# A change to a kernel

A Trainium2 kernel in raw Bass. Each change is traced through the code before it is run; then its result is given, and at the end why.

## The inputs

From the reference program:

~~~python
kernel_name = 'mk_lm_tower_d2_tok_ids512_r4_a0b03f'
~~~

The reference program's inputs, by name, type and shape:

~~~text
x: int32 [4, 512]
itok_BS_0_4999: int32 [4, 512]
fside_BS_numeric_value: float32 [4, 512]
mask_BS_i1_0: int32 [4, 512]
L0_tok_event_table: float32 [5000, 128]
L0_tok_value_table: float32 [1250, 128]
L0_tok_w1: float32 [1, 64]
L0_tok_b1: float32 [64]
L0_tok_w2: float32 [64, 128]
L0_tok_b2: float32 [128]
L0_attn_Wq: float32 [128, 128]
L0_attn_bq: float32 [128]
L0_attn_Wk: float32 [128, 128]
L0_attn_bk: float32 [128]
L0_attn_Wv: float32 [128, 128]
L0_attn_bv: float32 [128]
L0_attn_Wo: float32 [128, 128]
L0_attn_bo: float32 [128]
L0_ffn_Wq: float32 [128, 1024]
L0_ffn_bq: float32 [1024]
L0_ffn_keys: float32 [8, 2, 64, 64]
L0_ffn_w_down: float32 [4096, 128]
L0_ffn_w_up: float32 [4096, 128]
L1_attn_w_q: float32 [128, 512]
L1_attn_w_k: float32 [128, 512]
L1_attn_w_v: float32 [128, 512]
L1_attn_w_out: float32 [512, 128]
L1_attn_b_out: float32 [128]
L1_ffn_gate_weight: float32 [128, 16]
L1_ffn_w1: float32 [16, 128, 128]
L1_ffn_b1: float32 [16, 128]
L1_ffn_w2: float32 [16, 128, 128]
L1_ffn_b2: float32 [16, 128]
~~~

## The kernel

This version passes the check below. Parts that the changes do not touch are left out, as marked.

~~~python
import concourse.bass as bass
from concourse import mybir
from contextlib import ExitStack
def tower(nc, x_idx, val_idx, num_rows, mask_idx, event_table, value_table, tok_w1, tok_b1, tok_w2b2,
          a0_wqkv, a0_bqkv, a0_wo, a0_bo, pk_wqT, pk_bq, pk_keys, pk_down, pk_up,
          a1_wq, a1_wk, a1_wv, a1_wo, a1_bo, moe_gate, moe_w1, moe_b1, moe_w2, moe_b2, out):
    F32, F16, F32R = mybir.dt.float32, mybir.dt.float16, mybir.dt.float32r
    I32, U32, U16 = mybir.dt.int32, mybir.dt.uint32, mybir.dt.uint16
    ALU, ACT, AX = mybir.AluOpType, mybir.ActivationFunctionType, mybir.AxisListType
    ds = bass.ds
    P = 128
    B, S, D = 4, 512, 128
    TPB = S // P
    NT = B * TPB
    EPS = 1e-5
    HD = tok_w1.shape[0]
    H = 8
    UNITS = H * TPB
    DH0 = D // H
    AUG = 32
    HPG = P // AUG
    DH1 = 64
    NK, TOP = 64, 8
    HK = H * TOP
    NU, NV = 128, 32
    HALF = P // 2
    GT = 16
    GP = HALF // GT
    T2 = HALF // 2
    P_UNIT = 1024.0
    NG = NV // 4
    IG = 4
    NE, CAP = 16, S // 16 * 2
    EP = 32
    EMB = (0, 4, 5, 6)
    VD, VP = GP - 1, GP + 1
    LOGITS = (0, 1, 6)
    GATED = 9
    with ExitStack() as ctx:
        def sb(name, shape, dt=F32):
            return ctx.enter_context(nc.sbuf_tensor(name, shape, dt))
        def sem(name):
            return ctx.enter_context(nc.semaphore(name))
        bank = [ctx.enter_context(nc.psum_tensor(f"bank{i}", [P, 512], F32))[:, :] for i in range(2)]
        quad = ctx.enter_context(nc.psum_tensor("quad", [P, 4, 512], F32))
        bank += [quad[:, i, :] for i in range(4)]
        bank += [ctx.enter_context(nc.psum_tensor(f"bank{i}", [P, 512], F32))[:, :] for i in (6, 7)]
# ... lines 48 to 53 left out
        def h_tile(t):
            return h[:, ds(t * D, D)]
        stats = sb("stats", [P, TPB, 6])
        mv = sb("mv", [P, TPB, 2])
        veps = sb("veps", [P, TPB])
        rstd = sb("rstd", [P, TPB])
        xn = sb("xn", [P, TPB, D])
# ... lines 61 to 75 left out
        class Scope:
            def __init__(self):
                self.stack = ExitStack()
            def sb(self, name, shape, dt=F32):
                return self.stack.enter_context(nc.sbuf_tensor(name, shape, dt))
            def close(self):
                self.stack.close()
        class AttentionMemory:
            def __init__(self, n, sc, k_parts):
                self.qT = sc.sb(n + "_qT", [P, H, S], F32R)
                self.kT = sc.sb(n + "_kT", [P, k_parts, H, S], F32R)
                self.v = sc.sb(n + "_v", [P, TPB, H, P], F32R)
                self.eT = sc.sb(n + "_eT", [P, 2, 2, TPB, S], F32R)
                self.e = sc.sb(n + "_e", [P, 3, S])
                self.en = sc.sb(n + "_en", [P, 3, S])
                self.negmax = sc.sb(n + "_negmax", [P, 4])
                self.rowsum = sc.sb(n + "_rowsum", [P, 4])
                self.rrec = sc.sb(n + "_rrec", [P, 4])
# ... lines 94 to 116 left out
        sC = Scope()
# ... lines 118 to 134 left out
        i8 = sC.sb("i8", [P, H, 2, TOP], U32)
        i8e = sC.sb("i8e", [P, 2, TOP, H, TOP], F16)
        g_sb = sC.sb("g_sb", [P, 3, GT * NV])
        pair_s = sC.sb("pair_s", [P, H, TOP, TOP])
        b8 = sC.sb("b8", [P, H, TOP])
        bi = sC.sb("bi", [P, H, TOP], U16)
        bab = sC.sb("bab", [P, 2, HK], U16)
        ext = sC.sb("ext", [P, 2, TOP, HK], F16)
        ij = sC.sb("ij", [P, 2, HK], F16)
        jhi = sC.sb("jhi", [P, HK], F16)
        uvp = sC.sb("uvp", [P, 4, 2, HK], F16)
        p32 = sC.sb("p32", [P, HK])
        pe_ = sC.sb("pe_", [P, H, TOP])
        pz = sC.sb("pz", [P, 2, H])
        uv = sC.sb("uv", [P, 2, 2, HALF], F16)
        psp = sC.sb("psp", [P, 2, T2, 2, 2, 2], F16)
        sC.close()
        def weigh_args(t, c, k, weights):
            tok = slice(c * GT + k * GT // 2, c * GT + (k + 1) * GT // 2)
            return (vals.rearrange("p v (q t) -> p v q t", q=2)[:, :, :, tok],
                    relu_in_t[:, t % 2].rearrange("p v (q t) -> p v q t", q=2)[:, :, :, tok],
                    weights.rearrange("p (t q v) -> p v q t", q=2, v=NV), ALU.mult)
        def xnT_tile(t):
            return xnT[:, (t % TPB) * P:(t % TPB + 1) * P]
# ... lines 159 to 191 left out
            def __init__(self, n):
                self.var = sem(n + "_var_ready")
                self.rstd = sem(n + "_rstd_ready")
                self.xn = sem(n + "_xn_ready")
                self.ps = sem(n + "_xnT_in_psum")
                self.sb = sem(n + "_xnT_in_sbuf")
        lnB, lnC, lnD, lnE = LN("lnB"), LN("lnC"), LN("lnD"), LN("lnE")
# ... lines 199 to 219 left out
        augT_ps, augT_act, augT_dve = sem("augT_in_psum"), sem("augT_by_act"), sem("augT_by_dve")
        p1_ps, p1_hi, p1_lo = sem("proj1_in_psum"), sem("proj1_hi"), sem("proj1_lo")
        bq_b, kw_ps, kw_sb, kb_lo = sem("bq_spread"), sem("keyw_in_psum"), sem("keyw_in_sbuf"), sem("keyb_lo")
        kb_zero = sem("keyb_cleared")
        sc_ps, sc_sb, idx_rdy, i8e_rdy = sem("scores_in_psum"), sem("scores_in_sbuf"), sem("first_indices"), sem("indices_expanded")
        best, pexp, uvp_rdy = sem("best_ready"), sem("pexp"), sem("uvp_ready")
        uvpT_ps, uvpT_sb, onehot = sem("uvpT_in_psum"), sem("uvpT_in_sbuf"), sem("onehot_ready")
        g_ps, g_cp, vals_rdy, vals_pool = sem("g_in_psum"), sem("g_copied"), sem("vals_ready"), sem("vals_by_pool")
        in_ps, relu_rdy = sem("inner_in_psum"), sem("relu_ready")
        ffn_ps, ffn_add = sem("ffn_in_psum"), sem("ffn_added")
        lg_ps, lg_exp_in, lg_exp, aff_rdy = sem("gate_in_psum"), sem("gate_exp_in"), sem("gate_exp"), sem("aff_ready")
        affT_ps, affT_sb, gT_rdy, gN_ps, gN_rdy = sem("affT_in_psum"), sem("affT_in_sbuf"), sem("gT_ready"), sem("gN_in_psum"), sem("gN_ready")
        hid_ps, hid_sb, y_ps, y_add, b2_ps = sem("hid_in_psum"), sem("hid_ready"), sem("y_in_psum"), sem("y_added"), sem("b2_in_psum")
# ... lines 233 to 236 left out
        def _(sp):
# ... lines 238 to 255 left out
            sp.dma_start(wu_t[:], pk_up).then_inc(ld_exp, 16)
            sp.wait_ge(a0.add, B)
            sp.dma_start(vals_t[:, 0:1024], pk_wqT).then_inc(ld_pk, 16)
            sp.dma_start(vals_t[:, 1024:2048], pk_keys).then_inc(ld_pk, 16)
            sp.wait_ge(relu_rdy, NT * NV // IG)
            sp.dma_start(wq1, a1_wq).then_inc(ld_a1, 16)
            sp.dma_start(wk1, a1_wk).then_inc(ld_a1, 16)
            sp.dma_start(wv1, a1_wv).then_inc(ld_a1, 16)
            sp.wait_ge(ffn_add, NT)
            sp.dma_start(wo1[:], a1_wo.rearrange("p (h d) -> p h d", h=H)).then_inc(ld_wo1, 16)
            sp.dma_start(w1_flat, moe_w1).then_inc(ld_moe, 16)
# ... lines 267 to 273 left out
        def _(pool):
# ... lines 275 to 281 left out
            def gather(b):
                for t in range(b * TPB, (b + 1) * TPB):
                    for rows, idx, table in ((ev_rows, idx_e, event_table), (vv_rows, idx_v, value_table)):
                        nc.gpsimd.indirect_dma_start(
                            out=rows[:, t * D:(t + 1) * D], out_offset=None, in_=table,
                            in_offset=bass.IndirectOffsetOnAxis(ap=idx[:, t:t + 1].bitcast(U32), axis=0)).then_inc(gath[b], 16)
            pool.wait_ge(ld_idx, 32)
            gather(0)
            gather(1)
            def rstd_step(ln, i, n):
                pool.wait_ge(ln.var, i + 1)
                nc.gpsimd.tensor_tensor(rstd[:, 0:n], veps[:, 0:n], mhalf[:, 0:n], ALU.pow).then_inc(ln.rstd, 1)
            def normalise(a, b):
                m = a.mem
                for s in range(UNITS):
                    pool.wait_ge(a.rc, b * UNITS + s + 1)
                    if s >= 3:
                        pool.wait_ge(a.tr, b * UNITS + s - 2)
                    nc.gpsimd.tensor_tensor(m.en[:, s % 3, :], m.e[:, s % 3, :],
                                            m.rrec[:, s % 4:s % 4 + 1].to_broadcast([P, S]),
                                            ALU.mult).then_inc(a.nr, 1)
            def powers0(b):
                rstd_step(lnB, b, TPB)
                if isinstance(b, int) and b == 0:
                    gather(2)
                    gather(3)
                pool.wait_ge(sig2, b + 1)
                nc.gpsimd.tensor_tensor(st0[:, 2], st0[:, 1], phalf[:].rearrange("p (j h) -> p j h", j=TPB),
                                        ALU.pow).then_inc(sigma, 1)
# ... lines 311 to 314 left out
            normalise(a0, B - 1)
            pool.wait_ge(a0.add, B)
            nc.gpsimd.iota(iota_u[:], [[1, NU], [0, 2]], base=0, channel_multiplier=0,
                           allow_small_or_imprecise_dtypes=True)
# ... lines 319 to 321 left out
            nc.gpsimd.memset(psp[:], 0.0)
            nc.gpsimd.memset(ones_r[:].bitcast(F32), 1.0).then_inc(consts, 1)
            def weigh_second(t):
                for n, (c, k, slot) in enumerate(((0, 0, 2), (0, 1, 0), (1, 1, 1), (2, 1, 0), (3, 1, 1))):
                    pool.wait_ge(g_cp, t * VP + n + 1)
                    if n == 0:
                        pool.wait_ge(relu_rdy, (t + 1) * NG)
                    nc.gpsimd.tensor_tensor(*weigh_args(t, c, k, g_sb[:, slot, :])).then_inc(vals_pool, 1)
            rstd_step(lnC, 0, TPB)
            for t in range(NT):
                weigh_second(t)
                if t % TPB == 0 and t // TPB + 1 < B:
                    rstd_step(lnC, t // TPB + 1, TPB)
            rstd_step(lnD, 0, TPB)
            with pool.Fori(0, B - 1) as b:
                normalise(a1, b)
                rstd_step(lnD, b + 1, TPB)
            normalise(a1, B - 1)
            with pool.Fori(0, B) as b:
                rstd_step(lnE, b, TPB)
        @block.scalar
        def _(act):
            def copy_xnT(ln, i, n=S, src=None, dst=None):
                act.wait_ge(ln.ps, i + 1)
                nc.scalar.copy(xnT[:, 0:n] if dst is None else dst,
                               bank[7][:, 0:n]).then_inc(ln.sb, 1)
            def attention(a, b, next_ln=None):
                m = a.mem
                def exp(s):
                    act.wait_ge(a.mx, b * UNITS + s + 1)
                    if s >= 3:
                        act.wait_ge(a.nr, b * UNITS + s - 2)
                    nc.scalar.activation(m.e[:, s % 3, :], bank[LOGITS[s % 3]][:, :], ACT.Exp,
                                         bias=m.negmax[:, s % 4:s % 4 + 1],
                                         accum_out=m.rowsum[:, s % 4:s % 4 + 1]).then_inc(a.ex, 1)
                def expT_hi(s):
                    hd, j = s // TPB, s % TPB
                    act.wait_ge(a.tr, b * UNITS + s + 1)
                    if j == 0 and hd >= 2:
                        act.wait_ge(a.pv, b * UNITS + TPB * (hd - 1))
                    nc.scalar.copy(m.eT[:, hd % 2, 0, :, j * P:(j + 1) * P],
                                   bank[2 + s % 2].rearrange("p (c n) -> p c n", c=TPB)).then_inc(a.hi, 1)
                def outT(g):
                    act.wait_ge(a.pv, b * UNITS + TPB * a.group * (g + 1))
                    nc.scalar.copy(a.oT[:, g, :], bank[4 + g % 2]).then_inc(a.ots, 1)
                for s in range(UNITS + 9):
                    if s < UNITS:
# ... lines 369 to 380 left out
            def heads0(b):
# ... lines 382 to 388 left out
                act.wait_ge(k_aug_rdy, b + 1)
                nc.scalar.copy(k_st[:, :, :, 0, :].bitcast(F32R), k_aug[:].unsqueeze(2).to_broadcast([P, TPB * H, 2, AUG])).then_inc(st_hi, 1)
                act.wait_ge(v_zero, 1)
                for a in range(HPG):
# ... lines 393 to 395 left out
                for n in range(H):
                    act.wait_ge(augT_ps, b * 2 * H + n + 1)
                    nc.scalar.copy(mB.kT[:, 0, n, :], bank[n % 4][:, :]).then_inc(augT_act, 1)
                    if n == 3:
                        act.wait_ge(nf, b + 1)
                        nc.scalar.activation(st0[:, 6], st0[:, 5], ACT.Exp, scale=-1.0).then_inc(enf, 1)
                act.wait_ge(aug, b + 1)
                nc.scalar.copy(q_st[:, :, 0:2, :].bitcast(F32R), q_aug[:].unsqueeze(2).to_broadcast([P, TPB * H, 2, AUG])).then_inc(st_hi, 1)
                for n in range(0, H, 2):
                    act.wait_ge(augT_ps, b * 2 * H + H + n + 1)
                    nc.scalar.copy(mB.qT[:, n, :], bank[n % 4][:, :]).then_inc(augT_act, 1)
            copy_xnT(lnB, 0)
            heads0(0)
# ... lines 409 to 412 left out
            for n in range(2):
                act.wait_ge(kw_ps, n + 1)
                nc.scalar.copy(keyw[:, n * 512:(n + 1) * 512], bank[n][:, :]).then_inc(kw_sb, 1)
            act.wait_ge(kb_zero, 1)
            for n in range(2):
                act.wait_ge(kw_ps, n + 3)
                nc.scalar.copy(keyb[0:1, n * 512:(n + 1) * 512], bank[2 + n][0:1, :]).then_inc(kw_sb, 1)
            def copy_xnT_tile(t):
                copy_xnT(lnC, t, P, dst=xnT_tile(t))
            def copy_scores(t):
                if t >= 2:
                    act.wait_ge(idx_rdy, t - 1)
                for q in range(2):
                    act.wait_ge(sc_ps, t * 2 + q + 1)
                    nc.scalar.copy(sc[:, t % 2, 4 * q:4 * q + 4].rearrange("p h a n -> p (h a n)"),
                                   bank[q][:, :]).then_inc(sc_sb, 1)
            def relu_inner(t, first, last):
                if first == 0 and t >= 2:
                    act.wait_ge(vals_rdy, (t - 1) * VD)
                    act.wait_ge(vals_pool, (t - 1) * VP)
                for g in range(first, last):
                    act.wait_ge(in_ps, t * NG + g + 1)
                    nc.scalar.activation(relu_in_t[:, t % 2, IG * g:IG * g + IG, :],
                                         bank[g % 2][:, :].rearrange("p (v t) -> p v t", v=IG),
                                         ACT.Relu, scale=1.0 / P_UNIT).then_inc(relu_rdy, 1)
            def expand_indices(t):
                act.wait_ge(idx_rdy, t + 1)
                if t:
                    act.wait_ge(uvp_rdy, t)
                for s in range(2):
                    last = nc.scalar.copy(i8e[:, s], i8[:, :, s, :].rearrange("p h a -> p a h")
                                          .unsqueeze(3).to_broadcast([P, TOP, H, TOP]))
                last.then_inc(i8e_rdy, 1)
            def softmax_exp(t):
                act.wait_ge(best, t + 1)
                nc.scalar.activation(pe_[:], pe_[:], ACT.Exp).then_inc(pexp, 1)
            def copy_uvpT(t):
                act.wait_ge(uvpT_ps, t + 1)
                if t >= 2:
                    act.wait_ge(onehot, (t - 1) * GP)
                for q in range(2):
                    rows = slice(q * HALF, (q + 1) * HALF)
                    src = uvpT16[rows, :, q * HALF:(q + 1) * HALF]
                    nc.scalar.copy(uv[rows, t % 2], src[:, 0:2])
                    last = nc.scalar.copy(psp[rows, t % 2, :, :, q, :].rearrange("p t k a -> p k t a"),
                                          src[:, 2:4].rearrange("p k (t a) -> p k t a", a=2))
                last.then_inc(uvpT_sb, 1)
            def copy_weights(t, first, last):
                for c in range(first, last):
                    act.wait_ge(g_ps, t * GP + c + 1)
                    if c == 0:
                        nc.scalar.copy(g_sb[:, 2, :], quad[:, 0, :]).then_inc(g_cp, 1)
                    if c >= 2:
                        act.wait_ge(vals_pool, t * VP + c)
                    nc.scalar.copy(g_sb[:, c % 2, :], quad[:, 2 * (c % 2) + 1, :]).then_inc(g_cp, 1)
            copy_xnT_tile(0)
            copy_scores(0)
# ... lines 470 to 480 left out
            for t in range(NT):
                copy_weights(t, 0, 2)
                if t + 3 < NT:
                    copy_xnT_tile(t + 3)
                    copy_scores(t + 3)
                copy_weights(t, 2, GP)
                if t + 1 < NT:
                    relu_inner(t + 1, 0, 2)
                if t + 2 < NT:
                    expand_indices(t + 2)
                if t + 1 < NT:
                    relu_inner(t + 1, 2, 4)
                if t + 2 < NT:
                    softmax_exp(t + 2)
                if t + 1 < NT:
                    relu_inner(t + 1, 4, NG)
                if t + 2 < NT:
                    copy_uvpT(t + 2)
            def heads1(b):
                for n in range(2 * H + TPB):
                    act.wait_ge(p1_ps, b * (2 * H + TPB) + n + 1)
                    src = bank[n % 4][:, :]
                    if n < H:
                        nc.scalar.mul(mD.qT[:, n, :], src, a1.scale).then_inc(p1_hi, 1)
                    elif n < 2 * H:
                        nc.scalar.copy(mD.kT[:, 0, n - H, :], src).then_inc(p1_hi, 1)
                    else:
                        nc.scalar.copy(mD.v[:, n - 2 * H, :, 0:DH1],
                                       src.rearrange("p (h d) -> p h d", h=H)).then_inc(p1_hi, 1)
# ... lines 510 to 515 left out
            for b in range(B):
                act.wait_ge(lnE.ps, b + 1)
                nc.scalar.copy(xnT[:], bank[7][:, :])
                nc.scalar.copy(xnT_all[:, b * S:(b + 1) * S], bank[7][:, :]).then_inc(lnE.sb, 1)
            act.wait_ge(lg_exp_in, 1)
            nc.scalar.activation(logit, logit, ACT.Exp).then_inc(lg_exp, 1)
            def gelu(b, e):
                act.wait_ge(hid_ps, b * NE + e + 1)
                if isinstance(b, int) and b == 0 and e < 2:
                    pass
                else:
                    act.wait_ge(y_ps, b * NE + e - 1)
                nc.scalar.activation(hidT[:, e % 2, :], bank[e % 2][:, :], ACT.Gelu_apprx_tanh,
                                     bias=b1e[:, e:e + 1]).then_inc(hid_sb, 1)
            def keep_y0(e):
                act.wait_ge(y_ps, e + 1)
                nc.scalar.copy(y0[:, e, :], bank[2 + e % 2]).then_inc(y0_sb, 1)
            gelu(0, 0)
            act.wait_ge(affT_ps, 1)
            nc.scalar.copy(affT, bank[7][:, :]).then_inc(affT_sb, 1)
            for e in range(1, NE):
                gelu(0, e)
                keep_y0(e - 1)
                if e == GATED + 1:
                    act.wait_ge(gN_ps, 1)
                    nc.scalar.copy(gN, bank[6][:, :]).then_inc(gN_rdy, 1)
            keep_y0(NE - 1)
            with act.Fori(1, B) as b:
# ... lines 544 to 546 left out
        def _(dve):
            V = nc.vector
            def ln_stats(ln, first, n):
                for j in range(n):
                    V.bn_stats(stats[:, j, :], h_tile(first + j))
                dve.drain()
                for j in range(n):
                    V.bn_aggr(mv[:, j, :], stats[:, j, :])
                dve.drain()
                V.tensor_scalar(veps[:, 0:n], mv[:, 0:n, 1], EPS, None, ALU.add).then_inc(ln.var, 1)
            def ln_scale(ln, i, first, n):
                if ln is lnE and i:
                    dve.wait_ge(ln.ps, i)
                dve.wait_ge(ln.rstd, i + 1)
                for j in range(n):
                    last = V.tensor_scalar(xn[:, j, :], h_tile(first + j), mv[:, j, 0:1], rstd[:, j:j + 1],
                                           ALU.subtract, ALU.mult)
                last.then_inc(ln.xn, 1)
            def layer_norm(ln, i, first, n):
                ln_stats(ln, first, n)
                ln_scale(ln, i, first, n)
            def attention(a, b, next_ln=None):
                m = a.mem
                def rowmax(s):
                    dve.wait_ge(a.qk, b * UNITS + s + 1)
                    V.tensor_reduce(m.negmax[:, s % 4:s % 4 + 1], bank[LOGITS[s % 3]][:, :], AX.X, ALU.max,
                                    negate=True).then_inc(a.mx, 1)
                def invert(s):
                    dve.wait_ge(a.ex, b * UNITS + s + 1)
                    if s >= 4:
                        dve.wait_ge(a.nr, b * UNITS + s - 3)
                    V.reciprocal(m.rrec[:, s % 4:s % 4 + 1], m.rowsum[:, s % 4:s % 4 + 1]).then_inc(a.rc, 1)
                def expT_lo(s):
                    hd, j = s // TPB, s % TPB
                    dve.wait_ge(a.hi, b * UNITS + s + 1)
                    part = m.eT[:, hd % 2, :, :, j * P:(j + 1) * P]
                    V.tensor_tensor(part[:, 1], bank[2 + s % 2].rearrange("p (c n) -> p c n", c=TPB),
                                    part[:, 0].bitcast(F32), ALU.subtract).then_inc(a.lo, 1)
# ... lines 585 to 595 left out
            def residual(a, b):
                dve.wait_ge(a.proj, b + 1)
                V.tensor_tensor(h[:, ds(b * S, S)], h[:, ds(b * S, S)], bank[6], ALU.add).then_inc(a.add, 1)
# ... lines 599 to 607 left out
            def embed(b):
                span = slice(b * S, (b + 1) * S)
                dve.wait_ge(emb_ps, b + 1)
                V.tensor_tensor(h[:, span].rearrange("p (j d) -> p j d", j=TPB),
                                bank[EMB[b]][:, :].rearrange("p (j d) -> p j d", j=TPB),
                                mask_f[:, b * TPB:(b + 1) * TPB].unsqueeze(2).to_broadcast([P, TPB, D]), ALU.mult)
                dve.wait_ge(gath[b], 16 * 2 * TPB)
                V.tensor_tensor(ev_rows[:, span], ev_rows[:, span], vv_rows[:, span], ALU.add)
                dve.drain()
                V.tensor_tensor(h[:, span], h[:, span], ev_rows[:, span], ALU.add).then_inc(h_ready, 1)
                dve.drain()
            def heads0(b, before=None):
                def wide(s):
                    return st0[:, s].unsqueeze(3).to_broadcast([P, TPB, H, DH0])
# ... lines 622 to 661 left out
                dve.drain()
                V.tensor_tensor(st0[:, 5], st0[:, 3], st0[:, 4], ALU.mult).then_inc(nf, 1)
                dve.wait_ge(enf, b + 1)
                V.tensor_scalar(st0[:, 7], st0[:, 6], 1.0, None, ALU.add)
# ... lines 666 to 673 left out
                dve.drain()
                V.engine_nop().then_inc(aug, 1)
                dve.wait_ge(st_hi, 2 * b + 2)
                V.tensor_tensor(q_st[:, :, 2:4, :].bitcast(F32R), q_aug[:].unsqueeze(2).to_broadcast([P, TPB * H, 2, AUG]),
                                q_st[:, :, 0:2, :], ALU.subtract).then_inc(st_lo, 1)
                for n in range(1, H, 2):
                    dve.wait_ge(augT_ps, b * 2 * H + H + n + 1)
# ... lines 681 to 690 left out
            dve.wait_ge(ld_pk, 48)
            V.tensor_copy(bqb_s, bq_s[:].unsqueeze(2).to_broadcast([P, H, P])).then_inc(bq_b, 1)
            def half_max(t):
                dve.wait_ge(sc_sb, 2 * t + 2)
                for n in range(2 * H):
                    V.max(m8[:, n // 2, n % 2, :], sc[:, t % 2, n // 2, n % 2, :])
                dve.drain()
            def half_index(t, q):
                if q == 0 and t:
                    dve.wait_ge(i8e_rdy, t)
                for n in range(q * H, q * H + H):
                    last = V.max_index(i8[:, n // 2, n % 2, :], m8[:, n // 2, n % 2, :], sc[:, t % 2, n // 2, n % 2, :])
                if q:
                    last.then_inc(idx_rdy, 1)
            def pair_scores():
                V.tensor_tensor(pair_s[:], m8[:, :, 0, :].unsqueeze(3).to_broadcast([P, H, TOP, TOP]),
                                m8[:, :, 1, :].unsqueeze(2).to_broadcast([P, H, TOP, TOP]), ALU.add)
                dve.drain()
            def pair_best():
                for n in range(H):
                    V.max(b8[:, n, :], pair_s[:, n].rearrange("p a b -> p (a b)"))
                dve.drain()
                V.tensor_tensor(pe_[:], b8[:], b8[:, :, 0:1].to_broadcast([P, H, TOP]),
                                ALU.subtract).then_inc(best, 1)
                for n in range(H):
                    V.max_index(bi[:, n, :], b8[:, n, :], pair_s[:, n].rearrange("p a b -> p (a b)"))
                dve.drain()
            def expert_numbers(t):
                both = [P, 2, HK]
                flat = bi[:].rearrange("p h k -> p (h k)")
                V.tensor_scalar(bab[:, 1], flat, TOP - 1, None, ALU.bitwise_and)
                V.tensor_scalar(bab[:, 0], flat, 3, None, ALU.logical_shift_right)
                dve.wait_ge(pexp, t + 1)
                V.tensor_reduce(pz[:, 0], pe_[:], AX.X, ALU.add)
                dve.drain()
                V.tensor_tensor(ext[:], bab[:].unsqueeze(2).to_broadcast([P, 2, TOP, HK]),
                                iota8[:].unsqueeze(1).to_broadcast([P, 2, TOP, HK]), ALU.is_equal)
                V.reciprocal(pz[:, 1], pz[:, 0])
                dve.drain()
                dve.wait_ge(i8e_rdy, t + 1)
                V.tensor_tensor(ext[:], ext[:], i8e[:].rearrange("p s a h k -> p s a (h k)"), ALU.mult)
                V.scalar_tensor_tensor(p32[:].rearrange("p (h k) -> p h k", h=H), pe_[:], P_UNIT,
                                       pz[:, 1].unsqueeze(2).to_broadcast([P, H, TOP]), ALU.mult, ALU.mult)
                dve.drain()
                V.tensor_tensor(ext[:, :, 0:4], ext[:, :, 0:4], ext[:, :, 4:8], ALU.add)
                if t:
                    dve.wait_ge(uvpT_ps, t)
                V.tensor_copy(uvp[:, 2], p32[:].unsqueeze(1).to_broadcast(both))
                dve.drain()
                V.tensor_tensor(ext[:, :, 0:2], ext[:, :, 0:2], ext[:, :, 2:4], ALU.add)
                V.tensor_tensor(uvp[:, 3], p32[:].unsqueeze(1).to_broadcast(both), uvp[:, 2], ALU.subtract)
                dve.drain()
                V.tensor_tensor(ij[:], ext[:, :, 0], ext[:, :, 1], ALU.add)
                dve.drain()
                V.tensor_scalar(jhi[:], ij[:, 1], float(NV), None, ALU.is_ge)
                dve.drain()
                V.scalar_tensor_tensor(uvp[:, 0], ij[:, 0:1].to_broadcast(both), 2.0,
                                       jhi[:].unsqueeze(1).to_broadcast(both), ALU.mult, ALU.add)
                V.scalar_tensor_tensor(uvp[:, 1], jhi[:].unsqueeze(1).to_broadcast(both), -float(NV),
                                       ij[:, 1:2].to_broadcast(both), ALU.mult, ALU.add).then_inc(uvp_rdy, 1)
            def token_pairs(row, n, values):
                return row.rearrange("p (t a) -> p t a", a=2).unsqueeze(2).to_broadcast([P, n, values, 2])
            def one_hots(t):
                dve.wait_ge(uvpT_sb, t + 1)
                V.tensor_tensor(one_v[:], iota_u[:, 0:NV].unsqueeze(1).to_broadcast([P, T2, NV, 2]),
                                token_pairs(uv[:, t % 2, 1], T2, NV), ALU.is_equal)
                dve.drain()
                V.tensor_tensor(w_v[:].rearrange("p t k q v a -> p t (k q) v a"),
                                one_v[:].unsqueeze(2).to_broadcast([P, T2, 4, NV, 2]),
                                psp[:, t % 2].rearrange("p t k q a -> p t (k q) a").unsqueeze(3).to_broadcast([P, T2, 4, NV, 2]),
                                ALU.mult)
                n = GT // 2
                for c in range(GP):
                    V.tensor_tensor(one_u[:, c * n:(c + 1) * n], iota_u[:].unsqueeze(1).to_broadcast([P, n, NU, 2]),
                                    token_pairs(uv[:, t % 2, 0, c * GT:(c + 1) * GT], n, NU),
                                    ALU.is_equal).then_inc(onehot, 1)
            def weigh(t, c):
                dve.wait_ge(g_ps, t * GP + c + 1)
                if c == 1:
                    dve.wait_ge(relu_rdy, (t + 1) * NG)
                V.tensor_tensor(*weigh_args(t, c, 0, quad[:, 2 * (c % 2), :])).then_inc(vals_rdy, 1)
            def ffn_residual(t):
                dve.wait_ge(ffn_ps, t + 1)
                V.tensor_tensor(h_tile(t), h_tile(t), bank[6][:, 0:D], ALU.add).then_inc(ffn_add, 1)
            V.memset(keyb[:].bitcast(F32), 0.0).then_inc(kb_zero, 1)
            for n in range(2):
                dve.wait_ge(kw_sb, n + 3)
                cols = slice(n * 512, (n + 1) * 512)
                V.tensor_tensor(keyb[32:33, cols], bank[2 + n][0:1, :], keyb[0:1, cols].bitcast(F32),
                                ALU.subtract).then_inc(kb_lo, 1)
            layer_norm(lnC, 0, 0, TPB)
            dve.wait_ge(consts, 2)
            for t in range(2):
                half_max(t)
                half_index(t, 0)
                half_index(t, 1)
                pair_scores()
                pair_best()
                expert_numbers(t)
            for t in range(NT):
                one_hots(t)
                if t:
                    ffn_residual(t - 1)
                ahead = t + 2 < NT
# ... lines 795 to 801 left out
                weigh(t, 2)
                if ahead:
                    half_index(t + 2, 1)
                    pair_scores()
                weigh(t, 3)
                if ahead:
                    pair_best()
                    expert_numbers(t + 2)
                if t % TPB == 0 and t // TPB + 1 < B:
                    dve.wait_ge(lnC.ps, t + TPB)
                    ln_scale(lnC, t // TPB + 1, t + TPB, TPB)
            ffn_residual(NT - 1)
            dve.drain()
            def heads1(b, before=None):
                for n in range(2 * H + TPB):
                    if n == 2 * H and before is not None:
                        residual(a1, before)
                    dve.wait_ge(p1_hi, b * (2 * H + TPB) + n + 1)
                    src = bank[n % 4][:, :]
                    if n < H:
                        half = mD.qT[DH1:P, n, :]
                        V.scalar_tensor_tensor(half, src[DH1:P, :], a1.scale, half.bitcast(F32),
                                               ALU.mult, ALU.subtract).then_inc(p1_lo, 1)
                    elif n < 2 * H:
                        V.tensor_tensor(mD.kT[:, 1, n - H, :], src, mD.kT[:, 0, n - H, :].bitcast(F32),
                                        ALU.subtract).then_inc(p1_lo, 1)
                    else:
                        part = mD.v[:, n - 2 * H, :, :]
                        V.tensor_tensor(part[:, :, DH1:P], src.rearrange("p (h d) -> p h d", h=H),
                                        part[:, :, 0:DH1].bitcast(F32), ALU.subtract).then_inc(p1_lo, 1)
            layer_norm(lnD, 0, 0, TPB)
            heads1(0)
# ... lines 834 to 848 left out
            V.tensor_tensor(l3, l3, rmax[:, 0].unsqueeze(2).to_broadcast([P, NT, NE]),
                            ALU.subtract).then_inc(lg_exp_in, 1)
            dve.wait_ge(lg_exp, 1)
            V.tensor_reduce(rmax[:, 0], l3, AX.X, ALU.add)
# ... lines 853 to 855 left out
            V.tensor_tensor(aff.rearrange("p j b e -> p (j b) e")[:, :, 0:NE], l3,
                            rmax[:, 1].unsqueeze(2).to_broadcast([P, NT, NE]), ALU.mult).then_inc(aff_rdy, 1)
            dve.wait_ge(affT_sb, 1)
            for r in range(CAP // 8):
# ... lines 860 to 873 left out
            def add_y0(e):
                for j in range(TPB):
                    last = V.scalar_tensor_tensor(h[:, j * D:(j + 1) * D], y0[:, e, j * D:(j + 1) * D],
                                                  gN[:, j * P + e:j * P + e + 1], h[:, j * D:(j + 1) * D],
                                                  ALU.mult, ALU.add)
                return last
# ... lines 880 to 902 left out
        def _(pe):
            mm, tp = nc.tensor.matmul, nc.tensor.transpose
            def transpose_xn(ln, i, n=TPB):
                pe.wait_ge(ln.xn, i + 1)
                for j in range(n):
                    last = tp(bank[7][:, j * P:(j + 1) * P], xn[:, j, :], ident[:])
                last.then_inc(ln.ps, 1)
            def attention(a, b, logits, next_ln=None):
                m = a.mem
                def expT(s):
                    pe.wait_ge(a.nr, b * UNITS + s + 1)
                    if s >= 2:
                        pe.wait_ge(a.lo, b * UNITS + s - 1)
                    for c in range(TPB):
                        last = tp(bank[2 + s % 2][:, c * P:(c + 1) * P], m.en[:, s % 3, c * P:(c + 1) * P], ident[:])
                    last.then_inc(a.tr, 1)
                def pv(s):
                    hd, c = s // TPB, s % TPB
                    g = hd // a.group
                    if c == 0:
                        pe.wait_ge(a.lo, b * UNITS + TPB * (hd + 1))
                    if s % (TPB * a.group) == 0 and g >= 2:
                        pe.wait_ge(a.ots, b * a.groups + g - 1)
                    for part in range(2):
                        last = mm(bank[4 + g % 2], m.v[:, c, hd, :], m.eT[:, hd % 2, part, c, :],
                                  start=(hd % a.group == 0 and c == 0 and part == 0),
                                  stop=(hd % a.group == a.group - 1 and c == TPB - 1 and part == 1))
                    last.then_inc(a.pv, 1)
# ... lines 931 to 941 left out
            def project(a, b, wo, bo):
                pe.wait_ge(a.ots, b * a.groups + a.groups)
                for j in range(TPB):
                    dst = bank[6][:, j * D:(j + 1) * D]
                    for g in range(a.groups):
                        mm(dst, a.oT[:, g, j * P:(j + 1) * P], wo(g), start=(g == 0), stop=False)
                    last = mm(dst, ones[0:1, :], bo, start=False, stop=True)
                last.then_inc(a.proj, 1)
# ... lines 950 to 958 left out
            def logits0(s):
                hd, j = s // TPB, s % TPB
                mm(bank[LOGITS[s % 3]][:, :], mB.qT[:, hd, j * P:(j + 1) * P], mB.kT[:, 0, hd, :],
                   start=True, stop=True).then_inc(a0.qk, 1)
            def project0(b):
                project(a0, b, lambda g: wo0[:, g, :], bo0[:])
            def heads0(b, before=None):
# ... lines 966 to 971 left out
                for n in range(2 * H):
                    if n % H == 0:
                        pe.wait_ge(st_lo, 2 * b + n // H + 1)
                    if n >= 4:
                        if n - 4 < H or n % 2 == 0:
                            pe.wait_ge(augT_act, b * 12 + (n - 3 if n - 4 < H else H + (n - 4 - H) // 2 + 1))
                        else:
                            pe.wait_ge(augT_dve, b * 4 + (n - 4 - H) // 2 + 1)
# ... lines 980 to 1005 left out
            pe.wait_ge(kb_lo, 2)
            pe.wait_ge(consts, 2)
            pe.wait_ge(ld_exp, 32)
            def scores(t, inner_done):
                pe.wait_ge(lnC.xn, t // TPB + 1)
                if t >= 2:
                    pe.wait_ge(uvpT_sb, t - 1)
                tp(bank[7][:, 0:P], xn[:, t % TPB, :], ident[:]).then_inc(lnC.ps, 1)
                pe.wait_ge(lnC.sb, t + 1)
                if inner_done:
                    pe.wait_ge(relu_rdy, inner_done * NG)
                elif t:
                    pe.wait_ge(sc_sb, 2 * t)
                for q in range(2):
                    span = slice(q * 512, (q + 1) * 512)
                    mm(bank[q][:, :], xnT_tile(t), keyw[:, span], start=True, stop=False)
                    mm(bank[q][:, :], ones_r[:], keyb[:, span], start=False, stop=True).then_inc(sc_ps, 1)
            def transpose_uvp(t):
                pe.wait_ge(uvp_rdy, t + 1)
                if t:
                    pe.wait_ge(uvpT_sb, t)
                for n in range(4):
                    last = tp(uvpT16[:, n], uvp[:, n].rearrange("p q k -> p (q k)"), ident16[:])
                last.then_inc(uvpT_ps, 1)
            def inner(t, newest):
                for g in range(NG):
                    if newest is not None and g < 2:
                        pe.wait_ge(sc_sb, newest * 2 + g + 1)
                    else:
                        pe.wait_ge(relu_rdy, t * NG + g - 1)
                    for q in range(IG):
                        last = mm(bank[g % 2][:, q * P:(q + 1) * P], wd[:, IG * g + q, :], xnT_tile(t),
                                  start=True, stop=True)
                    last.then_inc(in_ps, 1)
            def spread(t, first, last):
                for c in range(first, last):
                    pe.wait_ge(onehot, t * GP + c + 1)
                    if c < 2 and t:
                        pe.wait_ge(g_cp, t * VP)
                        pe.wait_ge(vals_rdy, t * VD)
                    if c >= 2:
                        pe.wait_ge(g_cp, t * VP + c)
                    if c == 3:
                        pe.wait_ge(vals_rdy, t * VD + 1)
                    for i in range(GT):
                        half_pair = GT // 2
                        cols = slice(i % half_pair * 2 * NV, (i % half_pair + 1) * 2 * NV)
                        pair = c * GT + i
                        for k in range(2):
                            made = mm(quad[:, 2 * (c % 2) + i // half_pair, cols], one_u[:, pair // 2, :, pair % 2],
                                      w_v[:, pair // 2, k, :, :, pair % 2].rearrange("p q v -> p (q v)"),
                                      start=(k == 0), stop=(k == 1))
                    made.then_inc(g_ps, 1)
            def combine(t):
                pe.wait_ge(vals_rdy, (t + 1) * VD)
                pe.wait_ge(vals_pool, (t + 1) * VP)
                if t:
                    pe.wait_ge(ffn_add, t)
                for v in range(NV):
                    last = mm(bank[6][:, 0:D], vals[:, v, :], wu[:, v, :], start=(v == 0), stop=(v == NV - 1))
                last.then_inc(ffn_ps, 1)
# ... lines 1067 to 1071 left out
            transpose_uvp(1)
            for t in range(NT):
                spread(t, 0, 2)
                if t + 3 < NT:
                    scores(t + 3, t + 1)
                spread(t, 2, GP)
                if t + 1 < NT:
                    inner(t + 1, t + 3 if t + 3 < NT else None)
                combine(t)
                if t + 2 < NT:
                    transpose_uvp(t + 2)
            pe.wait_ge(ld_a1, 64)
            def logits1(s):
                hd, j = s // TPB, s % TPB
                for part in range(2):
                    last = mm(bank[LOGITS[s % 3]][:, :], mD.qT[:, hd, j * P:(j + 1) * P], mD.kT[:, part, hd, :],
                              start=(part == 0), stop=(part == 1))
                last.then_inc(a1.qk, 1)
            def project1(b):
                pe.wait_ge(ld_wo1, 16)
                project(a1, b, lambda g: wo1[:, g, :], bo1[:])
            def heads1(b, before=None):
                pe.wait_ge(lnD.sb, b + 1)
                for n in range(2 * H + TPB):
                    if n == 2 * H and before is not None:
                        project1(before)
                    if n >= 4:
                        pe.wait_ge(p1_lo, b * (2 * H + TPB) + n - 3)
                    if n < 2 * H:
                        w = (wq1, wk1)[n // H][:, (n % H) * P:(n % H + 1) * P]
                        last = mm(bank[n % 4][:, :], w, xnT[:], start=True, stop=True)
                    else:
                        j = n - 2 * H
                        last = mm(bank[n % 4][:, :], xnT[:, j * P:(j + 1) * P], wv1, start=True, stop=True)
                    last.then_inc(p1_ps, 1)
                pe.wait_ge(p1_lo, (b + 1) * (2 * H + TPB))
# ... lines 1108 to 1124 left out
            def up(b, e):
                if not (isinstance(b, int) and b == 0 and e < 2):
                    pe.wait_ge(hid_sb, b * NE + e - 1)
                mm(bank[e % 2][:, :], w1e[:, e, :], xnT_all[:, ds(b * S, S)], start=True, stop=True).then_inc(hid_ps, 1)
            def down(b, e):
                pe.wait_ge(hid_sb, b * NE + e + 1)
                for j in range(TPB):
                    last = mm(bank[2 + e % 2][:, j * D:(j + 1) * D], hidT[:, e % 2, j * P:(j + 1) * P], w2e[:, e, :],
                              start=True, stop=True)
                last.then_inc(y_ps, 1)
            def b2_term(b):
                if b >= 2:
                    pe.wait_ge(y_add, b - 1)
                for j in range(TPB):
                    last = mm(bank[4 + b % 2][:, j * D:(j + 1) * D], gT[b * EP:(b + 1) * EP, j * P:(j + 1) * P],
                              b2e[b * EP:(b + 1) * EP, :], start=True, stop=True)
                last.then_inc(b2_ps, 1)
# ... lines 1142 to 1167 left out
_OUT = ((4, 512, 128), "float32")
def kernel(**inputs):
# ... lines 1170 to 1173 left out
    P, H, NK = 128, 8, 64
    c = np.ascontiguousarray
    def twice(w):
        return c(np.broadcast_to(w.reshape(P, 8, 1, 64), (P, 8, 2, 64))).reshape(P, 1024)
# ... lines 1178 to 1216 left out
    aps = {k: nc.dram_tensor("in_" + k, a.shape, mybir.dt.from_np(a.dtype), kind="ExternalInput").ap()
           for k, a in arrays.items()}
    out = nc.dram_tensor("out_0", _OUT[0], mybir.dt.float32, kind="ExternalOutput").ap()
# ... lines 1220 to 1223 left out
~~~

## The check

Each version is built for the chip and then run in the instruction-level simulator with its race detector on. The run must end, and the outputs must be finite and agree with the reference within bounds. A version can fail by a data race, a semaphore race, a deadlock, NaN or inf, wrong values, a read of memory that it has not written, or a refusal by the build. The simulator fills memory that was never written with NaN and refuses most reads of bytes that still belong to an earlier tile.

## Change 1, to the kernel above

~~~diff
--- before.py
+++ after.py
@@ -141,11 +141,11 @@
         bab = sC.sb("bab", [P, 2, HK], U16)
         ext = sC.sb("ext", [P, 2, TOP, HK], F16)
         ij = sC.sb("ij", [P, 2, HK], F16)
-        jhi = sC.sb("jhi", [P, HK], F16)
+        jhi = sC.sb("jhi", [P, 2, HK], F16)
         uvp = sC.sb("uvp", [P, 4, 2, HK], F16)
         p32 = sC.sb("p32", [P, HK])
         pe_ = sC.sb("pe_", [P, H, TOP])
-        pz = sC.sb("pz", [P, 2, H])
+        pz = sC.sb("pz", [P, 3, H])
         uv = sC.sb("uv", [P, 2, 2, HALF], F16)
         psp = sC.sb("psp", [P, 2, T2, 2, 2, 2], F16)
         sC.close()
@@ -223,6 +223,7 @@
         kb_zero = sem("keyb_cleared")
         sc_ps, sc_sb, idx_rdy, i8e_rdy = sem("scores_in_psum"), sem("scores_in_sbuf"), sem("first_indices"), sem("indices_expanded")
         best, pexp, uvp_rdy = sem("best_ready"), sem("pexp"), sem("uvp_ready")
+        z_rdy, ij_rdy, p_done = sem("z_inverted"), sem("ij_ready"), sem("p_split")
         uvpT_ps, uvpT_sb, onehot = sem("uvpT_in_psum"), sem("uvpT_in_sbuf"), sem("onehot_ready")
         g_ps, g_cp, vals_rdy, vals_pool = sem("g_in_psum"), sem("g_copied"), sem("vals_ready"), sem("vals_by_pool")
         in_ps, relu_rdy = sem("inner_in_psum"), sem("relu_ready")
@@ -327,11 +328,44 @@
                     if n == 0:
                         pool.wait_ge(relu_rdy, (t + 1) * NG)
                     nc.gpsimd.tensor_tensor(*weigh_args(t, c, k, g_sb[:, slot, :])).then_inc(vals_pool, 1)
+            def expert_numbers(t):
+                both = [P, 2, HK]
+                pool.wait_ge(z_rdy, t + 1)
+                nc.gpsimd.tensor_tensor(p32[:].rearrange("p (h k) -> p h k", h=H), pe_[:],
+                                        pz[:, 2].unsqueeze(2).to_broadcast([P, H, TOP]), ALU.mult).then_inc(p_done, 1)
+                pool.drain()
+                if t:
+                    pool.wait_ge(uvpT_ps, t)
+                nc.gpsimd.tensor_copy(uvp[:, 2], p32[:].unsqueeze(1).to_broadcast(both))
+                pool.drain()
+                nc.gpsimd.tensor_tensor(uvp[:, 3], p32[:].unsqueeze(1).to_broadcast(both), uvp[:, 2], ALU.subtract)
+                pool.wait_ge(ij_rdy, t + 1)
+                nc.gpsimd.tensor_scalar(jhi[:, 0], ij[:, 1], float(NV), None, ALU.is_ge)
+                nc.gpsimd.tensor_scalar(jhi[:, 1], ij[:, 1], float(NV), float(NV), ALU.is_ge, ALU.mult)
+                pool.drain()
+                nc.gpsimd.tensor_tensor(uvp[:, 0], ij[:, 0:1].to_broadcast(both), jhi[:, 0:1].to_broadcast(both), ALU.add)
+                nc.gpsimd.tensor_tensor(uvp[:, 1], ij[:, 1:2].to_broadcast(both), jhi[:, 1:2].to_broadcast(both), ALU.subtract)
+                pool.drain()
+                nc.gpsimd.engine_nop().then_inc(uvp_rdy, 1)
+            def normalise_xn(i):
+                if i:
+                    pool.wait_ge(lnC.ps, i * TPB)
+                pool.drain()
+                for j in range(TPB):
+                    last = nc.gpsimd.tensor_scalar(xn[:, j, :], h_tile(i * TPB + j), mv[:, j, 0:1], rstd[:, j:j + 1],
+                                                   ALU.subtract, ALU.mult)
+                last.then_inc(lnC.xn, 1)
             rstd_step(lnC, 0, TPB)
+            normalise_xn(0)
+            expert_numbers(0)
+            expert_numbers(1)
             for t in range(NT):
                 weigh_second(t)
                 if t % TPB == 0 and t // TPB + 1 < B:
                     rstd_step(lnC, t // TPB + 1, TPB)
+                    normalise_xn(t // TPB + 1)
+                if t + 2 < NT:
+                    expert_numbers(t + 2)
             rstd_step(lnD, 0, TPB)
             with pool.Fori(0, B - 1) as b:
                 normalise(a1, b)
@@ -438,10 +472,10 @@
             def expand_indices(t):
                 act.wait_ge(idx_rdy, t + 1)
                 if t:
-                    act.wait_ge(uvp_rdy, t)
+                    act.wait_ge(ij_rdy, t)
                 for s in range(2):
-                    last = nc.scalar.copy(i8e[:, s], i8[:, :, s, :].rearrange("p h a -> p a h")
-                                          .unsqueeze(3).to_broadcast([P, TOP, H, TOP]))
+                    last = nc.scalar.mul(i8e[:, s], i8[:, :, s, :].rearrange("p h a -> p a h")
+                                         .unsqueeze(3).to_broadcast([P, TOP, H, TOP]), 2.0 - s)
                 last.then_inc(i8e_rdy, 1)
             def softmax_exp(t):
                 act.wait_ge(best, t + 1)
@@ -484,6 +518,8 @@
                     copy_xnT_tile(t + 3)
                     copy_scores(t + 3)
                 copy_weights(t, 2, GP)
+                if 2 <= t + 1 < NT:
+                    copy_uvpT(t + 1)
                 if t + 1 < NT:
                     relu_inner(t + 1, 0, 2)
                 if t + 2 < NT:
@@ -494,8 +530,6 @@
                     softmax_exp(t + 2)
                 if t + 1 < NT:
                     relu_inner(t + 1, 4, NG)
-                if t + 2 < NT:
-                    copy_uvpT(t + 2)
             def heads1(b):
                 for n in range(2 * H + TPB):
                     act.wait_ge(p1_ps, b * (2 * H + TPB) + n + 1)
@@ -706,10 +740,12 @@
                 V.tensor_tensor(pair_s[:], m8[:, :, 0, :].unsqueeze(3).to_broadcast([P, H, TOP, TOP]),
                                 m8[:, :, 1, :].unsqueeze(2).to_broadcast([P, H, TOP, TOP]), ALU.add)
                 dve.drain()
-            def pair_best():
+            def pair_best(t):
                 for n in range(H):
                     V.max(b8[:, n, :], pair_s[:, n].rearrange("p a b -> p (a b)"))
                 dve.drain()
+                if t:
+                    dve.wait_ge(p_done, t)
                 V.tensor_tensor(pe_[:], b8[:], b8[:, :, 0:1].to_broadcast([P, H, TOP]),
                                 ALU.subtract).then_inc(best, 1)
                 for n in range(H):
@@ -725,29 +761,21 @@
                 dve.drain()
                 V.tensor_tensor(ext[:], bab[:].unsqueeze(2).to_broadcast([P, 2, TOP, HK]),
                                 iota8[:].unsqueeze(1).to_broadcast([P, 2, TOP, HK]), ALU.is_equal)
+                if t:
+                    dve.wait_ge(p_done, t)
                 V.reciprocal(pz[:, 1], pz[:, 0])
                 dve.drain()
+                V.tensor_scalar(pz[:, 2], pz[:, 1], P_UNIT, None, ALU.mult).then_inc(z_rdy, 1)
                 dve.wait_ge(i8e_rdy, t + 1)
                 V.tensor_tensor(ext[:], ext[:], i8e[:].rearrange("p s a h k -> p s a (h k)"), ALU.mult)
-                V.scalar_tensor_tensor(p32[:].rearrange("p (h k) -> p h k", h=H), pe_[:], P_UNIT,
-                                       pz[:, 1].unsqueeze(2).to_broadcast([P, H, TOP]), ALU.mult, ALU.mult)
                 dve.drain()
                 V.tensor_tensor(ext[:, :, 0:4], ext[:, :, 0:4], ext[:, :, 4:8], ALU.add)
+                dve.drain()
+                V.tensor_tensor(ext[:, :, 0:2], ext[:, :, 0:2], ext[:, :, 2:4], ALU.add)
+                dve.drain()
                 if t:
-                    dve.wait_ge(uvpT_ps, t)
-                V.tensor_copy(uvp[:, 2], p32[:].unsqueeze(1).to_broadcast(both))
-                dve.drain()
-                V.tensor_tensor(ext[:, :, 0:2], ext[:, :, 0:2], ext[:, :, 2:4], ALU.add)
-                V.tensor_tensor(uvp[:, 3], p32[:].unsqueeze(1).to_broadcast(both), uvp[:, 2], ALU.subtract)
-                dve.drain()
-                V.tensor_tensor(ij[:], ext[:, :, 0], ext[:, :, 1], ALU.add)
-                dve.drain()
-                V.tensor_scalar(jhi[:], ij[:, 1], float(NV), None, ALU.is_ge)
-                dve.drain()
-                V.scalar_tensor_tensor(uvp[:, 0], ij[:, 0:1].to_broadcast(both), 2.0,
-                                       jhi[:].unsqueeze(1).to_broadcast(both), ALU.mult, ALU.add)
-                V.scalar_tensor_tensor(uvp[:, 1], jhi[:].unsqueeze(1).to_broadcast(both), -float(NV),
-                                       ij[:, 1:2].to_broadcast(both), ALU.mult, ALU.add).then_inc(uvp_rdy, 1)
+                    dve.wait_ge(uvp_rdy, t)
+                V.tensor_tensor(ij[:], ext[:, :, 0], ext[:, :, 1], ALU.add).then_inc(ij_rdy, 1)
             def token_pairs(row, n, values):
                 return row.rearrange("p (t a) -> p t a", a=2).unsqueeze(2).to_broadcast([P, n, values, 2])
             def one_hots(t):
@@ -778,14 +806,14 @@
                 cols = slice(n * 512, (n + 1) * 512)
                 V.tensor_tensor(keyb[32:33, cols], bank[2 + n][0:1, :], keyb[0:1, cols].bitcast(F32),
                                 ALU.subtract).then_inc(kb_lo, 1)
-            layer_norm(lnC, 0, 0, TPB)
+            ln_stats(lnC, 0, TPB)
             dve.wait_ge(consts, 2)
             for t in range(2):
                 half_max(t)
                 half_index(t, 0)
                 half_index(t, 1)
                 pair_scores()
-                pair_best()
+                pair_best(t)
                 expert_numbers(t)
             for t in range(NT):
                 one_hots(t)
@@ -805,11 +833,8 @@
                     pair_scores()
                 weigh(t, 3)
                 if ahead:
-                    pair_best()
+                    pair_best(t + 2)
                     expert_numbers(t + 2)
-                if t % TPB == 0 and t // TPB + 1 < B:
-                    dve.wait_ge(lnC.ps, t + TPB)
-                    ln_scale(lnC, t // TPB + 1, t + TPB, TPB)
             ffn_residual(NT - 1)
             dve.drain()
             def heads1(b, before=None):
@@ -1009,7 +1034,7 @@
             def scores(t, inner_done):
                 pe.wait_ge(lnC.xn, t // TPB + 1)
                 if t >= 2:
-                    pe.wait_ge(uvpT_sb, t - 1)
+                    pe.wait_ge(uvpT_sb, max(min(t - 1, 2), t - 2))
                 tp(bank[7][:, 0:P], xn[:, t % TPB, :], ident[:]).then_inc(lnC.ps, 1)
                 pe.wait_ge(lnC.sb, t + 1)
                 if inner_done:
@@ -1075,11 +1100,11 @@
                 if t + 3 < NT:
                     scores(t + 3, t + 1)
                 spread(t, 2, GP)
+                if 2 <= t + 1 < NT:
+                    transpose_uvp(t + 1)
                 if t + 1 < NT:
                     inner(t + 1, t + 3 if t + 3 < NT else None)
                 combine(t)
-                if t + 2 < NT:
-                    transpose_uvp(t + 2)
             pe.wait_ge(ld_a1, 64)
             def logits1(s):
                 hd, j = s // TPB, s % TPB
~~~

### Trace

1. Hunks in order.
- `jhi` becomes [P, 2, HK] F16; `pz` becomes [P, 3, H].
- New semaphores `z_rdy`, `ij_rdy`, `p_done`.
- Pool gains `expert_numbers(t)` (p32, uvp, jhi; reads pe_, pz, ij) and `normalise_xn(i)` (xn; reads h, mv, rstd), with their calls.
- ACT `expand_indices` waits `ij_rdy` instead of `uvp_rdy`, and scales i8e by 2 or 1.
- ACT `copy_uvpT(t + 1)` moves ahead of `relu_inner`.
- DVE `pair_best(t)` waits `p_done`; DVE `expert_numbers` stops at `ij`; lnC scaling leaves DVE.
- PE `scores` waits a smaller `uvpT_sb`; `transpose_uvp(t + 1)` precedes `inner`.

2. Shapes and space. `jhi` grows by 128 bytes and `pz` by 32 bytes per partition; the total cannot be formed, and the growth is small. `jhi[:, 0]` and `ij[:, 1]` are both [P, HK]; `jhi[:, 0:1].to_broadcast(both)` is [P, 2, HK], matching `uvp[:, 0]`. Three semaphores are added against the 256 on the core, of which some are reserved; the total is not fully printed.

3. Arithmetic. With `2.0 - s`, slot 0 of i8e holds 2i and slot 1 holds j. Old: uvp0 = 2i + jhi, uvp1 = j - 32*jhi. New: `ij[:, 0]` = 2i, `jhi[:, 0]` = (j >= 32), `jhi[:, 1]` = 32*(j >= 32); the sum and difference give the same values. The largest is 127, exact in F16. P_UNIT is 1024, a power of two, so moving it into `pz[:, 2]` alters no rounding in normal range. Values agree.

4. Are the Pool operands legal? p32, pe_, pz, uvp, ij, jhi, xn, h, mv and rstd are all SBUF buffers; none is PSUM, which the Trainium skill forbids to GpSimd. Scalar operands `mv[:, j, 0:1]` and `rstd[:, j:j + 1]` are both F32. The ALU ops are add, subtract, mult and is_ge. ACT `mul` on the U32 input is a constant scale of what was a copy. The skill raises no objection to these.

5. Pool ordering inside `expert_numbers`. p32 is written, then `pool.drain()`, then `uvp[:, 2]`, drain, then `uvp[:, 3]` reads p32 and `uvp[:, 2]`. Both jhi writes precede a drain before uvp0 and uvp1. The final drain precedes `engine_nop().then_inc(uvp_rdy, 1)`, so the increment covers all four uvp slots, and the next trip's p32, jhi writes come after that drain. In `normalise_xn`, `pool.drain()` stands between the `pow` that writes rstd and its readers. Does a following Pool instruction see stale data on another core? Every operand is lane-local, and drains sit there anyway.

6. Cross-engine for pe_ and pz. Pool t waits `z_rdy` t+1; DVE raised it after `dve.wait_ge(pexp, t + 1)` and after the pz reciprocal and a drain, so pe_ is exponentiated and `pz[:, 2]` written. Reuse: DVE's pe_ write for t waits `p_done` t, hence after Pool's multiply t-1, which is also the only Pool reader of pz. `pz[:, 2]` for t comes after the same wait. ACT's in-place exp follows `best`, later still. Closed.

7. Cross-engine for ij, i8e, uvp.
- ij: Pool reads after `ij_rdy` t+1; DVE rewrites only after `dve.wait_ge(uvp_rdy, t)`, which follows the Pool drain.
- i8e: ACT's write for t waits `ij_rdy` t; DVE's multiply for t-1 precedes that ij add through drains.
- uvp: Pool's first write for t waits `uvpT_ps` t, so transposes 0..t-1 have completed; PE reads after `uvp_rdy` t+1.
- ext: each of the three folds is separated by a drain.

8. xn, now written by Pool, and mv, now read by Pool. `normalise_xn(1)` runs in Pool trip 0 after `rstd_step(lnC, 1, TPB)`, which waits `lnC.var` 2. It waits `lnC.ps` 4, meaning tiles 0..3 are transposed. PE's `scores(4)` waits `lnC.xn` 2. Can DVE's next statistics overwrite mv while Pool reads? The exact place of those calls is in the lines left out (795 to 801), after `one_hots(t)`. For the first, `one_hots(0)` waits `uvpT_sb` 1, reached through PE from `uvp_rdy` 1, which Pool raises after `normalise_xn(0)` and drains. For trip 4, `one_hots(4)` waits `uvpT_sb` 5, from `uvp_rdy` 5, in Pool trip 2, after `normalise_xn(1)`. Trip 8 repeats the pattern. lnD's statistics come after all `one_hots`. h: `normalise_xn(1)` reads tiles 4..7, and `ffn_residual(4)` comes only in DVE trip 5. Closed by that uvp chain.

9. Bank shared by `uvpT16` and the xn transposes. The alias of `uvpT16` is left out; the `uvpT_sb` wait in `scores` before writing `bank[7]` suggests bank 7. The last transpose before `scores(3)` in PE trip 0 is number 1; the wait is max(min(2,2),1) = 2, copies 0 and 1 done. `scores(4)` in trip 1: last is still 1 (trip 0 has `2 <= 1` false); wait max(2,2) = 2. `scores(5)` in trip 2: last is 2; wait 3. `scores(15)` in trip 12: last is 12; wait 13. Each covers exactly the last transposed tile. In the other direction, each `scores` waits `lnC.sb` t+1 before PE goes on, so ACT has read bank 7 before `transpose_uvp` writes it; `transpose_uvp(t)` also waits `uvpT_sb` t. `scores(2)` keeps its value 1. No bank conflict arises here.

10. Deadlock, prologue. Pool: expert 0 needs DVE's z_rdy 1 and ij_rdy 1, then raises uvp_rdy 1. DVE pair_best(1) waits p_done 1, raised before any uvpT wait. DVE's ij for tile 1 waits uvp_rdy 1. Pool expert 1 waits `uvpT_ps` 1, which DVE awaited before in the same role. ACT's expand 1 waits an earlier event than before. ACT and PE prologues are partly left out but gain no later wait from these changes.

11. Deadlock, middle trip t = 5. PE: spread(5), scores(8), `transpose_uvp(6)` needs `uvp_rdy` 7, raised by Pool expert 6 in trip 4. That needs DVE expert 6 in DVE trip 4, ACT expand 6 and softmax 6 in ACT trip 4, and `uvpT_ps` 6 from PE trip 4. None depends on PE past the transpose in trip 5. `uvpT_sb` 6 comes from ACT trip 4.
ACT trip 5: `copy_uvpT(6)` waits `uvpT_ps` 7 and `onehot` 20, given by `one_hots(4)`; then `relu_inner(6)` waits `vals_pool` 25, from `weigh_second(4)`, before Pool expert 6.
Pool trip 5: after `weigh_second(5)`, expert 7 blocks on DVE trip 5, which needs ACT expand and softmax 7; those need `inner(6)`, which precedes `combine(5)`. No cycle closes.
Pool trip 4: `normalise_xn(2)` needs `lnC.ps` 8 from `scores(7)` in PE trip 4, before Pool's later work matters.

12. Last trips. `transpose_uvp` runs for t = 1..14, tiles 2..15; the prologue has the first two. ACT's condition `2 <= t + 1 < NT` matches. Pool experts cover 0..15. `normalise_xn` runs at t = 0, 4, 8, so lnC.xn reaches 4, which `scores(15)` needs. `ln_scale` for lnC is gone from DVE, so `lnC.xn` and `uvp_rdy` each have Pool as sole producer. No mixed increments.

13. The riskiest new access is Pool's read of mv while DVE recomputes it; the `one_hots` wait on `uvpT_sb`, chained to `uvp_rdy`, closes it. The riskiest weakened wait, in `scores`, matches the moved transposes tile by tile. Remaining doubt lies in unprinted prologues and in Pool operand acceptance. The forecast is that the version passes.

Verdict before the run: it passes the check (chance of passing: 85 in 100).

### Result

The version passed the check. It also gave the right result on a Trainium2 chip.

## Why change 1 passed

A near version was refused by the build:

~~~text
ValueError: I-489: Engine Pool is invalid for TensorScalarPtr instruction. Must be DVE. A scalar_tensor_tensor runs only on the Vector engine (DVE), and the compiler refuses the program. Use nc.vector.scalar_tensor_tensor
  line 1246, in kernel: tower(nc, *aps.values(), out)
  line 274, in tower: @block.gpsimd
  line 361, in _: expert_numbers(0)
  line 345, in expert_numbers: nc.gpsimd.scalar_tensor_tensor(uvp[:, 0], ij[:, 0:1].to_broadcast(both), 2.0,
~~~

From that version to this one (the hunks that bear on the fault; one other is left out):

~~~diff
--- before.py
+++ after.py
@@ -142,5 +142,5 @@
         ext = sC.sb("ext", [P, 2, TOP, HK], F16)
         ij = sC.sb("ij", [P, 2, HK], F16)
-        jhi = sC.sb("jhi", [P, HK], F16)
+        jhi = sC.sb("jhi", [P, 2, HK], F16)
         uvp = sC.sb("uvp", [P, 4, 2, HK], F16)
         p32 = sC.sb("p32", [P, HK])
@@ -341,10 +341,9 @@
                 nc.gpsimd.tensor_tensor(uvp[:, 3], p32[:].unsqueeze(1).to_broadcast(both), uvp[:, 2], ALU.subtract)
                 pool.wait_ge(ij_rdy, t + 1)
-                nc.gpsimd.tensor_scalar(jhi[:], ij[:, 1], float(NV), None, ALU.is_ge)
+                nc.gpsimd.tensor_scalar(jhi[:, 0], ij[:, 1], float(NV), None, ALU.is_ge)
+                nc.gpsimd.tensor_scalar(jhi[:, 1], ij[:, 1], float(NV), float(NV), ALU.is_ge, ALU.mult)
                 pool.drain()
-                nc.gpsimd.scalar_tensor_tensor(uvp[:, 0], ij[:, 0:1].to_broadcast(both), 2.0,
-                                               jhi[:].unsqueeze(1).to_broadcast(both), ALU.mult, ALU.add)
-                nc.gpsimd.scalar_tensor_tensor(uvp[:, 1], jhi[:].unsqueeze(1).to_broadcast(both), -float(NV),
-                                               ij[:, 1:2].to_broadcast(both), ALU.mult, ALU.add)
+                nc.gpsimd.tensor_tensor(uvp[:, 0], ij[:, 0:1].to_broadcast(both), jhi[:, 0:1].to_broadcast(both), ALU.add)
+                nc.gpsimd.tensor_tensor(uvp[:, 1], ij[:, 1:2].to_broadcast(both), jhi[:, 1:2].to_broadcast(both), ALU.subtract)
                 pool.drain()
                 nc.gpsimd.engine_nop().then_inc(uvp_rdy, 1)
@@ -476,6 +475,6 @@
                     act.wait_ge(ij_rdy, t)
                 for s in range(2):
-                    last = nc.scalar.copy(i8e[:, s], i8[:, :, s, :].rearrange("p h a -> p a h")
-                                          .unsqueeze(3).to_broadcast([P, TOP, H, TOP]))
+                    last = nc.scalar.mul(i8e[:, s], i8[:, :, s, :].rearrange("p h a -> p a h")
+                                         .unsqueeze(3).to_broadcast([P, TOP, H, TOP]), 2.0 - s)
                 last.then_inc(i8e_rdy, 1)
             def softmax_exp(t):
~~~

The easiest place to break was the engine of the moved arithmetic. The old Vector code formed `uvp[:, 0]` and `uvp[:, 1]` with `scalar_tensor_tensor`. Moved unchanged to `nc.gpsimd`, that call is refused: the message names `nc.gpsimd.scalar_tensor_tensor(uvp[:, 0], ij[:, 0:1].to_broadcast(both), 2.0,` and says the instruction runs only on the Vector engine. The rule comes from the message.

This version uses plain `nc.gpsimd.tensor_tensor` with `ALU.add` and `ALU.subtract`. The missing factors are supplied elsewhere: `2.0 - s` in `expand_indices` makes `ij[:, 0]` equal 2i, and the second `jhi` row, `ALU.is_ge, ALU.mult`, holds 32 or 0. So uvp still gets 2i + (j >= 32) and j - 32*(j >= 32), at most 127, exact in F16.

The move also needs ordering. `pool.wait_ge(ij_rdy, t + 1)` and `dve.wait_ge(uvp_rdy, t)` guard `ij` both ways, `p_done` guards `pe_` and `pz`, and the last `pool.drain()` stands before the nop that raises `uvp_rdy`. The near version stopped in the build, so no run shows what its other lines would do. The chip result was reported separately from the simulator pass.

The trace in hindsight. Step 3 decided the values: the scale in i8e and the second `jhi` row replace the two fused operations. Steps 6 to 9 and 11 closed the reuse and waits; their recounted values hold (onehot 20, `vals_pool` 25, `uvpT_sb` 2, 2, 3 and 13).

Step 4 is the thin one. It accepted the Pool instructions because the skill "raises no objection", and did not notice why `scalar_tensor_tensor` had been replaced; the run settles that these Pool operations build. Step 8 rested on unprinted statistics calls, step 9 on a guessed bank for `uvpT16`, and step 10 on partly unprinted prologues. The result shows that no checked failure arises there.

To carry over. When arithmetic moves from the Vector engine to GpSimd, check each instruction kind for the new engine, `scalar_tensor_tensor` first; if it is split into plain operations, check that every constant factor is supplied elsewhere.
